# A change to a kernel

A Trainium2 kernel in raw Bass. Each change is traced through the code before it is run; then its result is given, and at the end why.

## The inputs

The reference program's inputs, by name, type and shape:

~~~text
x: float32 [1, 4096, 512]
ctx_1024: float32 [1, 3202, 512]
g_xattn: float32 [1]
g_ffn: float32 [1]
L0_xattn_w_sim: float32 [1536]
L0_xattn_b_sim: float32 [1]
L0_xattn_W_qv: float32 [2048, 512]
L0_xattn_b_qv: float32 [512]
L0_ffn_w_router: float32 [512, 8]
L0_ffn_b_router: float32 [8]
L0_ffn_w1: float32 [8, 512, 2048]
L0_ffn_b1: float32 [8, 2048]
L0_ffn_w2: float32 [8, 2048, 512]
L0_ffn_b2: float32 [8, 512]
~~~

## The kernel

This version passes the check below. Parts that the changes do not touch are left out, as marked.

~~~python
from contextlib import ExitStack
import concourse.bass as bass
from concourse import mybir
ALU = mybir.AluOpType
ACT = mybir.ActivationFunctionType
F32 = mybir.dt.float32
F16 = mybir.dt.float16
I32 = mybir.dt.int32
U32 = mybir.dt.uint32
AX = mybir.AxisListType
RMAX = bass.bass_isa.ReduceOp.max
P = 128
# ... lines 13 to 19 left out
class Steps:
    def __init__(self, eng, sem, call, per, start=0):
        self.eng, self.sem, self.per, self.n = eng, sem, per, 0
        self.base = call * per + start
    def step(self, instruction):
        instruction.then_inc(self.sem, 1)
        self.n += 1
        assert self.n <= self.per
    def wait(self):
        self.eng.wait_ge(self.sem, self.base + self.n)
    def link(self, instruction):
        self.step(instruction)
        self.wait()
# ... lines 33 to 38 left out
def cutter(arena):
    off = [0]
    def take(shape, dtype, at=None):
# ... lines 42 to 44 left out
        words = n * (2 if dtype == F16 else 4) // 4
        a = off[0] if at is None else at
        if at is None:
            off[0] += words
# ... lines 49 to 57 left out
    return take, off
def attention(nc, ps, arena, cst, x, ctx, w_sim, b_sim, feats, rows, hc_out):
    D = x.shape[1]
    KD = D // P
    NI, J = x.shape[0], ctx.shape[0]
    IB = 256
    NB = NI // IB
    QT = IB // P
    JT = -(-J // P)
    NP = JT // 2
    JR = J - (JT - 1) * P
    AHEAD = 5
    SLOTS = NP + AHEAD
    assert JT == 2 * NP
    take, off = cutter(arena)
    ctxT = take([2, KD, JT * P], F16)
    S = take([SLOTS, 2, IB], F32)
    at = off[0]
    ctxN = take([JT, 2, D], F16)
    raw = take([JT, D], F32, at)
    eT = take([2, 2, KD, IB], F16)
    qT = take([2, KD, IB], F16)
    prob = take([3, 2, 2, IB], F16)
# ... lines 81 to 84 left out
    R = take([IB], F32)
    wrow = take([IB], F32)
    dg = take([2, QT, P], F32)
    xs = take([QT, D], F32)
    eh = take([QT, 2, D], F16)
    es = take([KD, P], F32)
    ehs = take([2, IB], F32)
    at = off[0]
    hq = take([KD, IB], F32)
    ch = take([2, 2, D], F16, at)
    feat = take([2, 2, KD, IB], F16)
    e32 = take([KD, IB], F32)
    w1b = take([D], F32)
# ... lines 98 to 105 left out
    bs = take([1], F32)
    stats, mv, sd, rs = take([QT, 6], F32), take([QT, 2], F32), take([QT], F32), take([QT], F32)
    m2 = take([2, QT], F32)
    top, new, neg, rr, ws = (take([1], F32) for _ in range(5))
# ... lines 110 to 116 stand in the diff
    psT = [ps[:, 2 + h, :].bitcast(F16).rearrange("p (c i) -> p c i", i=P) for h in range(2)]
    psE = ps[:, 6, :].bitcast(F16).rearrange("p (c i) -> p c i", i=P)
    psL = ps[:, 6, 0:IB]
    psC = ps[:, 7, :]
    with ExitStack() as st:
        def sem(name):
            return st.enter_context(nc.semaphore(name))
# ... lines 124 to 132 left out
        x_loaded, ln_step, ln_sd, ln_hi, ln_t, et_ready, et_out, q_step, q_hi = (sem(s) for s in (
            "x_loaded", "ln_step", "ln_sd", "ln_hi", "ln_t", "et_ready", "et_out", "q_step", "q_hi"))
        qk_done, scores_ready, max_done, sub_done, exp_done, hi_done, p_ready, slot_free, av_done = (
            sem(s) for s in ("qk_done", "scores_ready", "max_done", "sub_done", "exp_done",
                             "hi_done", "p_ready", "slot_free", "av_done"))
        merge_done, mT_done, dg_step, mb_done, mb_ready, lsum_done, acc_step = (sem(s) for s in (
            "merge_done", "mT_done", "dg_step", "mb_done", "mb_ready", "lsum_done", "acc_step"))
# ... lines 140 to 144 left out
        LK = 5 * QT + 2
        QK = QT * (KD + 2)
        ACK, HK, EK, DK = KD + 1, 5, 2 * KD, 2 * QT + 2
        @block.sync
        def _(sp):
            def load_x(b):
                sp.dma_start(xs, x[bass.ds(b * IB, IB), :].rearrange("(q p) d -> p q d", p=P))\
                    .then_inc(x_loaded, 16)
            def store_e(b):
                sp.wait_ge(et_ready, QT * b + QT)
# ... lines 155 to 158 left out
            def store_f(c):
                sp.wait_ge(f_lo, KD * c + KD)
                sp.dma_start(feats[bass.ds(c, 1), :, 1:3, :].rearrange("o p f c -> (o p) (f c)"),
                             feat.rearrange("p f s k i -> p (f s k i)")).then_inc(f_out, 16)
# ... lines 163 to 174 stand in the diff
                                .then_inc(const_loaded, 16)
                    sp.dma_start(w1b, w_sim[0:D].partition_broadcast(P)).then_inc(const_loaded, 16)
                    sp.dma_start(bs, b_sim.partition_broadcast(P)).then_inc(const_loaded, 16)
            sp.wait_ge(tail_zero, 1)
# ... lines 179 to 182 left out
            for b in range(2):
                sp.wait_ge(ln_step, LK * (b + 1))
                load_x(b + 1)
                store_e(b)
            with sp.Fori(2, NB - 1) as b:
                sp.wait_ge(ln_step, LK * (b + 1))
                load_x(b + 1)
                store_e(b)
                store_f(b - 2)
            store_f(NB - 3)
            store_e(NB - 1)
            store_f(NB - 2)
            store_f(NB - 1)
            sp.wait_ge(rows_blank, 16)
        @block.gpsimd
        def _(pool):
            pool.memset(raw[:, JT - 1, :], 0.0).then_inc(tail_zero, 1)
            pool.memset(onesf, 1.0).then_inc(made, 1)
            pool.memset(identf, 0.0).then_inc(made, 1)
# ... lines 202 to 206 left out
            pool.iota(blank[:, D:D + 1].bitcast(U32), pattern=[[0, 1]], base=NI, channel_multiplier=0)\
                .then_inc(made, 1)
            pool.memset(pad[0:JR, :], 0.0).then_inc(made, 1)
            pool.affine_select(out=identf, in_=identf, compare_op=ALU.not_equal, fill=1.0, base=0,
# ... lines 211 to 216 left out
        def _(dve):
            def norm_stats(b):
                s = Steps(dve, ln_step, b, LK)
# ... lines 220 to 226 left out
            def norm(b):
                s = Steps(dve, ln_step, b, LK)
                s.n = 2 * QT
                dve.wait_ge(ln_sd, b + 1)
                s.link(dve.reciprocal(rs, sd))
                for q in range(QT):
                    s.step(dve.tensor_scalar(xs[:, q, :], xs[:, q, :], mv[:, q, 0:1], rs[:, q:q + 1],
                                             ALU.subtract, ALU.mult))
            def norm_lo(b):
                s = Steps(dve, ln_step, b, LK)
                s.n = 3 * QT + 1
                for q in range(QT):
                    dve.wait_ge(ln_hi, QT * b + q + 1)
                    s.step(dve.tensor_tensor(eh[:, q, 1, :], xs[:, q, :], eh[:, q, 0, :], ALU.subtract))
# ... lines 241 to 246 left out
            def query(b, q):
                s = Steps(dve, q_step, b, QK)
                s.n = q * (KD + 2)
                et = eT[:, bass.ds(b % 2, 1)].rearrange("p o s k i -> p (o s) k i")[:, :, :, q * P:(q + 1) * P]
                dve.wait_ge(et_ready, QT * b + q + 1)
                if q:
                    s.wait()
                s.link(dve.tensor_tensor(es, et[:, 0], et[:, 1], ALU.add))
# ... lines 255 to 260 stand in the diff
            def scale_of(s, sc, p2, m):
                s.link(dve.tensor_scalar(p2.bitcast(I32), m.bitcast(I32), EXPONENT, None, ALU.bitwise_and))
                s.link(dve.tensor_scalar(sc.bitcast(I32), p2.bitcast(I32), -1, float((254 + TOP) << 23),
                                         ALU.mult, ALU.add))
            def running_max(b, t):
                n = b * NP + t
                dve.wait_ge(scores_ready, n + 3)
                if t == 0:
                    dve.tensor_copy(M, slot_of(n)).then_inc(max_done, 1)
                else:
                    dve.wait_ge(max_done, n)
                    dve.tensor_tensor(M, M, slot_of(n), ALU.max).then_inc(max_done, 1)
# ... lines 273 to 291 left out
            def low_and_sum(a, first):
                dve.wait_ge(hi_done, a + 1)
                pr = prob[:, bass.ds(a % 3, 1)].rearrange("p o s h i -> p (o s) h i")
                dve.scalar_tensor_tensor(out=pr[:, 1], in0=slot_of(a), scalar=P_SCALE, in1=pr[:, 0],
                                         op0=ALU.mult, op1=ALU.subtract).then_inc(p_ready, 1)
                if first:
                    dve.tensor_copy(L, slot_of(a)).then_inc(slot_free, 1)
# ... lines 299 to 307 stand in the diff
                                         AX.X, ALU.max))
                s.link(dve.tensor_tensor(m2[:, 1, :], m2[:, 0, :], ew[:, bass.ds(c * QT, QT)], ALU.add))
                for n in range(2):
                    for q in range(QT):
                        s.step(dve.tensor_scalar(dg[:, n, q, :], identf, m2[:, n, q:q + 1], None, ALU.mult))
            def take_acc(c):
                s = Steps(dve, acc_step, c, ACK)
                dve.wait_ge(lsum_done, c + 1)
                s.link(dve.reciprocal(R, psL))
                dve.wait_ge(av_done, NP * (c + 1) + 3)
# ... lines 318 to 334 left out
            def pool_top(c):
                s = Steps(dve, hc_step, c, HK)
# ... lines 337 to 339 left out
            def pool_part(c, k):
                s = Steps(dve, e_step, c, EK)
                s.n = 2 * k
                et = eT[:, bass.ds(c % 2, 1)].rearrange("p o s k i -> p (o s) k i")
                if k:
                    s.wait()
                s.link(dve.tensor_tensor(e32[:, k, :], et[:, 0, k, :], et[:, 1, k, :], ALU.add))
                if k == 0:
                    dve.wait_ge(hc_w, 2 * c + 2)
                s.step(dve.tensor_tensor_reduce(out=Mc, in0=e32[:, k, :], in1=wrow, scale=1.0, scalar=0.0,
                                                op0=ALU.mult, op1=ALU.add, accum_out=hcp[:, k:k + 1]))
            def pool_update(c):
                s = Steps(dve, hc_step, c, HK)
                s.n = 3
                dve.wait_ge(e_step, EK * (c + 1))
                dve.tensor_copy(top, new)
                s.step(dve.scalar_tensor_tensor(out=hc, in0=hc, scalar=rr[:, 0:1], in1=hcp,
                                                op0=ALU.mult, op1=ALU.add))
# ... lines 358 to 371 stand in the diff
                    running_max(b, 1)
                low_and_sum(a0, True)
                pool_top(b - 1)
                if not last:
                    for t in range(2, AHEAD):
                        running_max(b, t)
                for t in range(NP):
                    if t + 1 < NP:
# ... lines 380 to 404 stand in the diff
            dve.memset(wtot, 0.0).then_inc(setup, 1)
            dve.wait_ge(made, 9)
            dve.tensor_copy(ident, identf).then_inc(setup, 1)
# ... lines 408 to 410 left out
            s = Steps(dve, setup, 0, 11)
# ... lines 412 to 419 left out
            norm(0)
            norm_lo(0)
            for g in range(GROUPS):
                dve.wait_ge(ctx_loaded[g], 16)
                dve.tensor_reduce(cmax[:, g * GT:(g + 1) * GT], raw[:, g * GT:(g + 1) * GT, :], AX.X, ALU.max,
                                  apply_absolute_value=True)
# ... lines 426 to 431 stand in the diff
            dve.wait_ge(setup, 12)
            s = Steps(dve, g_step, 0, 7)
            s.step(dve.tensor_reduce(gmax, cmax, AX.X, ALU.max))
# ... lines 435 to 441 left out
            for t in range(NP):
                if t + 1 < NP:
                    split_pair(t + 1)
                if t >= 1:
                    running_max(0, t - 1)
                if t == 1:
                    norm_stats(1)
                if t == 3:
                    norm(1)
                if t == 4:
                    norm_lo(1)
# ... lines 453 to 458 stand in the diff
            iteration(NB - 1, norms=False)
            iteration(NB, last=True, norms=False)
            take_acc(NB - 1)
            for k in range(KD):
                products(NB - 1, k)
                lows(NB - 1, k)
        @block.scalar
        def _(act):
# ... lines 467 to 474 left out
            def turned(t):
                act.wait_ge(ct_done, 2 * t + 3)
                act.copy(ctxT[:, :, :, 2 * t * P:(2 * t + 1) * P],
                         psT[0].rearrange("p (s k) i -> p s k i", s=2)).then_inc(ct_act, 1)
            def norm_sd(b):
                act.wait_ge(ln_step, LK * b + 2 * QT)
                act.activation(sd, mv[:, :, 1], ACT.Sqrt, bias=lneps[:, 0:1], scale=1 / LN_SCALE ** 2)\
                   .then_inc(ln_sd, 1)
            def norm_hi(b):
# ... lines 484 to 497 stand in the diff
                act.wait_ge(q_step, QK * b + (KD + 2) * q + KD + 1)
                act.copy(qT[:, 0, :, q * P:(q + 1) * P], es).then_inc(q_hi, 1)
            def scores(b, t):
                n = b * NP + t
                act.wait_ge(qk_done, n + 1)
                act.wait_ge(slot_free, n + 1)
                slot = S[:, bass.ds(n % SLOTS, 1)].rearrange("p o h i -> p (o h) i")
                bank = psS[:, bass.ds(n % 2, 1)].rearrange("p o h i -> p (o h) i")
                if t < NP - 1:
                    act.activation(slot, bank, ACT.Identity, bias=zero[:, 0:1], scale=sinv[:, 0:1])\
                       .then_inc(scores_ready, 1)
                else:
                    act.activation(slot[:, 0, :], bank[:, 0, :], ACT.Identity, bias=zero[:, 0:1], scale=sinv[:, 0:1])
                    act.activation(slot[:, 1, :], bank[:, 1, :], ACT.Identity, bias=pad[:, 0:1], scale=sinv[:, 0:1])\
                       .then_inc(scores_ready, 1)
# ... lines 513 to 520 left out
            def high_hq(c, k):
                if k == 0:
                    act.wait_ge(acc_step, ACK * (c + 1))
                    act.wait_ge(f_out, 16 * (c + 1))
                act.copy(feat[:, 0, 0, k, :], hq[:, k, :]).then_inc(f_hi, 1)
            def high_eh(c, k):
                act.wait_ge(f_eh, KD * c + k + 1)
# ... lines 528 to 537 stand in the diff
                probabilities(a0 + 1)
                if not last:
                    for t in range(2, AHEAD):
                        scores(b, t)
                act.wait_ge(hc_step, HK * (b - 1) + 3)
                act.activation(rr, top, ACT.Exp, bias=neg[:, 0:1]).then_inc(hc_w, 1)
                act.activation(wrow, Mb[:, 1, :], ACT.Exp, bias=neg[:, 0:1], accum_out=ws).then_inc(hc_w, 1)
# ... lines 545 to 569 stand in the diff
            split_pair(0)
            for t in range(NP):
                if t + 1 < NP:
                    split_pair(t + 1)
                turned(t)
                if t >= 1:
                    scores(0, t - 1)
                if t == 2:
# ... lines 578 to 585 stand in the diff
            iteration(1, first=True)
            with act.Fori(2, NB - 1) as b:
                iteration(b)
            iteration(NB - 1, norms=False)
            iteration(NB, last=True, norms=False)
            for k in range(KD):
                high_hq(NB - 1, k)
# ... lines 593 to 607 stand in the diff
                    if t:
                        pe.wait_ge((ct_act, ct_dve)[h], t)
                    for s in range(2):
                        for k in range(KD):
                            mm = pe.transpose(psT[h][:, s * KD + k, :], ch[:, h, s, k * P:(k + 1) * P], ident)
                    mm.then_inc(ct_done, 1)
            def scores(b, t):
                n = b * NP + t
                pe.wait_ge(scores_ready, n + 1)
                for h in range(2):
                    out = psS[:, bass.ds(n % 2, 1), h, :].rearrange("p o i -> p (o i)")
                    for k in range(KD):
                        for s, r in ((0, 0), (0, 1), (1, 0)):
                            mm = pe.matmul(out, ctxT[:, s, k, (2 * t + h) * P:(2 * t + h + 1) * P], qT[:, r, k, :],
                                           start=(k == 0 and s + r == 0), stop=(k == KD - 1 and s == 1))
                mm.then_inc(qk_done, 1)
            def products(b, t):
                a = (b - 1) * NP + t
                pe.wait_ge(p_ready, a + 1)
                for h in range(2):
                    for k in range(KD):
                        for s, r in ((0, 0), (0, 1), (1, 0)):
                            mm = pe.matmul(
                                psA[:, k, :], ctxN[:, 2 * t + h, s, k * P:(k + 1) * P],
                                prob[:, bass.ds(a % 3, 1), r, h, :].rearrange("p o i -> p (o i)"),
                                start=(t + h + s + r == 0), stop=(t == NP - 1 and h == 1 and s == 1))
                mm.then_inc(av_done, 1)
            def sums(c):
                pe.wait_ge(slot_free, SLOTS + NP * (c + 1))
# ... lines 637 to 656 stand in the diff
                    pe.wait_ge(acc_step, ACK * (b - 1))
                if first:
                    pe.wait_ge(c_kept, JT)
                for t in range(NP):
# ... lines 661 to 672 stand in the diff
                    turn_ctx(t + 1)
                pe.wait_ge(ct_act, t + 1)
                pe.wait_ge(ct_dve, t + 1)
# ... lines 676 to 683 stand in the diff
            iteration(NB - 1, norms=False)
            iteration(NB, last=True, norms=False)
            sums(NB - 1)
def merge_and_route(nc, ps, arena, cst, x, w_qv, b_qv, g_x, g_f, w_r, b_r, feats, rows, x1_out, hc_in):
    D = x.shape[1]
    KD = D // P
    NI = x.shape[0]
    IB = 256
    NB, QT = NI // IB, IB // P
# ... lines 693 to 695 left out
    FT = 3 * KD
# ... lines 697 to 699 left out
    Wt = take([FT, 2, D], F16)
    ft = [take([3, 2, KD, IB], F16) for _ in range(2)]
    W = take([4 * KD, D], F32)
    x2 = [take([QT, D], F32) for _ in range(2)]
    xn = take([QT, D], F32)
    row = [take([QT, ROW], F32) for _ in range(2)]
    halves = [r.bitcast(F16) for r in row]
    xT = take([QT, 2, KD, P], F16)
    bqb, brb = take([D], F32), take([E], F32)
    wr, wrs = take([KD, E], F32), take([KD, 2, E], F16)
# ... lines 710 to 712 left out
    cY, cR, tx, tf, rw = (take([1], F32) for _ in range(5))
# ... lines 714 to 724 left out
    mask = take([QT, E], F16)
    count = take([E], F32)
    base, pos, ohp = take([QT, E], F32), take([QT, E], F32), take([2, QT, E], F32)
    pk, kp, dst, away = (take([2, QT], F32) for _ in range(4))
    dsti = [take([2, QT], U32) for _ in range(2)]
    wk, wsum, wi = take([2, QT], F32), take([QT], F32), take([QT], F32)
    tri, ones = take([P], F16), take([P], F16)
    trif = take([P], F32)
# ... lines 733 to 739 stand in the diff
        def sem(name):
            return st.enter_context(nc.semaphore(name))
        w_loaded, p_loaded, made, mx_done, mx_all, prep, w_hi, w_lo, t_done = (sem(s) for s in (
            "w_loaded", "p_loaded", "made2", "mx_done", "mx_all", "prep", "w_hi", "w_lo", "t_done"))
# ... lines 744 to 746 left out
        y_done, y_step, sd_done, hi_done, turned, xt_ready, logits, e_done, r_step, counted = (sem(s) for s in (
            "y_done", "y_step", "sd_done", "row_hi", "turned", "xt_ready", "logits", "e_done", "r_step",
# ... lines 749 to 752 left out
        YK = 2 * QT + 2 * QT + 1 + 2 * QT
# ... lines 754 to 756 left out
        def _(sp):
# ... lines 758 to 763 left out
            def load(b, v):
                sp.dma_start(ft[v].rearrange("p f s k i -> p (f s k i)"),
                             feats[bass.ds(b, 1)].rearrange("o p f c -> (o p) (f c)")).then_inc(f_loaded[v], 16)
                sp.dma_start(x2[v], x[bass.ds(b * IB, IB), :].rearrange("(q p) d -> p q d", p=P))\
                    .then_inc(x_loaded[v], 16)
            def store(b, v, n):
                sp.wait_ge(y_step, YK * b + 2 * QT)
                apart(sp, sp_passed)
                sp.dma_start(x1_out[bass.ds(b * IB, IB), :].rearrange("(q p) d -> p q d", p=P), x2[v])\
# ... lines 773 to 777 left out
            with sp.Fori(0, NB // 2 - 1) as n:
                for v in range(2):
                    store(2 * n + v, v, n)
                    sp.wait_ge(y_step, YK * (2 * n + v + 1))
                    apart(sp, sp_passed)
                    sp.wait_ge(y_done, QT * (2 * n + v + 1))
                    load(2 * n + v + 2, v)
            for v in range(2):
                store(NB - 2 + v, v, NB // 2 - 1)
        @block.gpsimd
        def _(pool):
# ... lines 789 to 800 left out
            with pool.Fori(0, NB // 2) as n:
# ... lines 802 to 813 left out
        def _(dve):
            def y_part(b, v, q):
                s = Steps(dve, y_step, b, YK)
                s.n = 2 * q
                dve.wait_ge(y_done, QT * b + q + 1)
                s.link(dve.tensor_tensor(x2[v][:, q, :], x2[v][:, q, :], bqb, ALU.add))
                s.step(dve.scalar_tensor_tensor(out=x2[v][:, q, :], in0=psY[:, q, :], scalar=cY[:, 0:1],
                                                in1=x2[v][:, q, :], op0=ALU.mult, op1=ALU.add))
            def norm_part(b, v, n):
                s = Steps(dve, y_step, b, YK)
                s.n = 2 * QT
                s.wait()
                for q in range(QT):
                    s.step(dve.bn_stats(stats[:, q, :], x2[v][:, q, :]))
# ... lines 828 to 833 left out
                for q in range(QT):
                    s.step(dve.tensor_scalar(xn[:, q, :], x2[v][:, q, :], mv[:, q, 0:1], rs[:, q:q + 1],
                                             ALU.subtract, ALU.mult))
                for q in range(QT):
                    dve.wait_ge(hi_done, QT * b + q + 1)
                    s.step(dve.tensor_tensor(halves[v][:, q, D:2 * D], xn[:, q, :], halves[v][:, q, 0:D], ALU.subtract))
                assert s.n == YK
            def route_1(c):
                s = Steps(dve, r_step, c, RK)
# ... lines 843 to 864 left out
            def route_2(c, v, n):
                s = Steps(dve, r_step, c, RK)
# ... lines 867 to 888 left out
                info = row[v][:, :, D:D + 4]
# ... lines 890 to 902 left out
            s = Steps(dve, prep, 0, 40)
# ... lines 904 to 930 left out
            s.step(dve.tensor_scalar(cY, up2, tx[:, 0:1], 2.0 ** -TOP, ALU.mult, ALU.mult))
# ... lines 932 to 936 left out
            for v in range(2):
                s.step(dve.memset(row[v][:, :, D:D + 4], 0.0))
            ready = s.n
            s.wait()
            for k in range(FT):
                dve.wait_ge(w_hi, k + 1)
                dve.scalar_tensor_tensor(out=Wt[:, k, 1, :], in0=W[:, k, :], scalar=sc3[:, k // KD:k // KD + 1],
                                         in1=Wt[:, k, 0, :], op0=ALU.mult, op1=ALU.subtract).then_inc(w_lo, 1)
            def body(b, v, n, routed=True):
                dve.wait_ge(x_loaded[v], 16 * (n + 1))
                y_part(b, v, 0)
                if routed:
                    route_1(b - 1)
                y_part(b, v, 1)
                norm_part(b, v, n)
                if routed:
                    route_2(b - 1, 1 - v, n if v else n - 1)
            body(0, 0, 0, routed=False)
            body(1, 1, 0)
            with dve.Fori(1, NB // 2) as n:
                body(2 * n, 0, n)
                body(2 * n + 1, 1, n)
            route_1(NB - 1)
            route_2(NB - 1, 1, NB // 2 - 1)
        @block.scalar
        def _(act):
# ... lines 963 to 965 left out
            for k in range(FT):
                if k == 0:
                    act.wait_ge(prep, 17 + KD)
                act.mul(Wt[:, k, 0, :], W[:, k, :], sc3[:, k // KD:k // KD + 1]).then_inc(w_hi, 1)
            def body(b, v, n, routed=True):
                if routed:
# ... lines 972 to 978 stand in the diff
                act.activation(sd, mv[:, :, 1], ACT.Sqrt, bias=lneps[:, 0:1], scale=1 / LN_SCALE ** 2)\
                   .then_inc(sd_done, 1)
                act.wait_ge(row_free[v], n + 1)
                for q in range(QT):
                    act.wait_ge(y_step, YK * b + 4 * QT + 2 + q)
                    act.copy(halves[v][:, q, 0:D], xn[:, q, :]).then_inc(hi_done, 1)
# ... lines 985 to 991 stand in the diff
            body(0, 0, 0, routed=False)
            body(1, 1, 0)
            with act.Fori(1, NB // 2) as n:
                body(2 * n, 0, n)
                body(2 * n + 1, 1, n)
# ... lines 997 to 1024 stand in the diff
                                           start=(k + s + r == 0), stop=(k == KD - 1 and s == 1))
                mm.then_inc(logits, 1)
            def counts(c):
                pe.wait_ge(r_step, RK * c + R1)
                pe.matmul(psK[:, 0:QT, :], tri, mask, start=True, stop=True)
# ... lines 1030 to 1039 stand in the diff
            body(0, 0, 0, routed=False)
            body(1, 1, 0)
# ... lines 1042 to 1048 stand in the diff
    KD, KF = D // P, F // P
    CAP = rows.shape[0] // E
    ST = CAP // P
    HALF = CAP // 2
# ... lines 1053 to 1055 left out
    take, off = cutter(arena)
    hT = take([KF, 2, CAP], F16)
    XT = take([2, KD, CAP], F16)
    Xr = take([ST, ROW], F32)
    Xh = Xr.bitcast(F16)
    h32 = [take([CAP], F32) for _ in range(2)]
    w1s = take([2, KD * F], F16)
    raw = take([KD * F], F32)
    w2s = take([2, KF * D], F16)
    b2b = take([D], F32)
    o32 = [take([D], F32) for _ in range(2)]
    oa = [take([D], F32) for _ in range(2)]
# ... lines 1068 to 1073 left out
    ident, identf = cst["ident"], cst["identf"]
    psH = ps[:, 0:4, 0:HALF].rearrange("p (v h) i -> p v h i", h=2)
    psO = ps[:, 4:6, :]
    psX = ps[:, 6, :].bitcast(F16).rearrange("p (c i) -> p c i", i=P)
    psB = ps[:, 7, 0:P]
    with ExitStack() as st:
        def sem(name):
            return st.enter_context(nc.semaphore(name))
# ... lines 1082 to 1084 left out
        x_loaded, x_turned, xt_ready, a_step = (sem(s) for s in ("rows_loaded", "x_turned", "xt3_ready", "a_step"))
# ... lines 1086 to 1092 left out
        def _(sp):
            def load_w(u, e, second):
                for c in range(4):
                    if second:
                        src = w2[bass.ds(e, 1), c * (F // 4):(c + 1) * (F // 4), :]\
                            .rearrange("o (j p) d -> p (o j) d", p=P)
                        dst = raw.rearrange("p (j d) -> p j d", d=D)[:, c * (KF // 4):(c + 1) * (KF // 4), :]
# ... lines 1100 to 1156 left out
        def _(dve):
            def max_part(u, c, second):
                dve.wait_ge(raw_loaded[c], 16 * (u + 1))
                n = KD * F // 4
                s = Steps(dve, mx_step, u, 5)
# ... lines 1162 to 1167 left out
            def scales(u, second):
                s = Steps(dve, s_step, u, SK)
# ... lines 1170 to 1178 left out
                else:
                    s.step(dve.tensor_scalar(s1.bitcast(I32), wp2.bitcast(I32), -1, float((254 + TOP) << 23),
                                             ALU.mult, ALU.add))
                    s.link(dve.scalar_tensor_tensor(out=hb, in0=mw, scalar=float(D), in1=mb, op0=ALU.mult,
# ... lines 1183 to 1194 left out
            def weights_of(e):
                s = Steps(dve, a_step, e, AK)
                info = Xr[:, :, D:D + 4]
# ... lines 1198 to 1203 left out
            def keep_weights(e):
                s = Steps(dve, a_step, e, AK)
# ... lines 1206 to 1260 left out
        def _(act):
# ... lines 1262 to 1267 left out
            def turned(e, t):
                act.wait_ge(x_turned, ST * e + t + 1)
                act.copy(XT[:, :, :, t * P:(t + 1) * P], psX.rearrange("p (s k) i -> p s k i", s=2))\
                   .then_inc(xt_ready, 1)
# ... lines 1272 to 1308 left out
        def _(pe):
            def turn(e, t):
                if t:
                    pe.wait_ge(xt_ready, ST * e + t)
                else:
                    pe.wait_ge(x_loaded, 16 * (e + 1))
                for s in range(2):
                    for k in range(KD):
                        mm = pe.transpose(psX[:, s * KD + k, :], Xh[:, t, s * D + k * P:s * D + (k + 1) * P], ident)
                mm.then_inc(x_turned, 1)
            def layer_1(e):
                pe.wait_ge(xt_ready, ST * (e + 1))
                pe.wait_ge(s_lo, CH * (2 * e + 1))
                for f in range(KF):
# ... lines 1323 to 1325 left out
                    for k in range(KD):
                        for s, r in ((0, 0), (0, 1), (1, 0)):
                            for h in range(2):
                                mm = pe.matmul(psH[:, f % 2, h, :], w1s[:, s, k * F + f * P:k * F + (f + 1) * P],
                                               XT[:, r, k, h * HALF:(h + 1) * HALF],
                                               start=(k + s + r == 0), stop=(k == KD - 1 and s == 1))
                    mm.then_inc(h_done, 1)
            def layer_2(e, more=True):
                pe.wait_ge(s_lo, CH * (2 * e + 2))
                for t in range(ST):
# ... lines 1336 to 1340 left out
                    for f in range(KF):
                        if t == 0:
                            pe.wait_ge(h_lo, e * KF + f + 1)
                        for s, r in ((0, 0), (0, 1), (1, 0)):
                            mm = pe.matmul(psO[:, t % 2, :], hT[:, f, s, t * P:(t + 1) * P],
                                           w2s[:, r, f * D:(f + 1) * D],
                                           start=(f + s + r == 0), stop=(f == KF - 1 and s == 1))
                    mm.then_inc(o_done, 1)
            pe.wait_ge(b1_loaded, 16)
            pe.transpose(psB, b1n, identf).then_inc(b1_turned, 1)
# ... lines 1351 to 1357 left out
def gated_layer(nc, x, ctx, g_x, g_f, w_sim, b_sim, w_qv, b_qv, w_r, b_r, w1, b1, w2, b2, out):
    x, ctx, out = (a.rearrange("o n d -> (o n) d") for a in (x, ctx, out))
    NI, D = x.shape
    E = w_r.shape[1]
    CAP = max(1, int(1.25 * NI / E))
    ROW = D + 4
    with ExitStack() as st:
        def sbuf(name, shape, dtype):
            return st.enter_context(nc.sbuf_tensor(name, shape, dtype))[:]
        arena = sbuf("arena", [P, 52400], F32)
        cst = {"ident": sbuf("ident", [P, P], F16), "identf": sbuf("identf", [P, P], F32),
               "onesf": sbuf("onesf", [P, P], F32)}
        pooled = sbuf("pooled", [P, 8], F32)
        hc = {"hc": pooled[:, 0:4], "wtot": pooled[:, 4:5], "ctx_inv": pooled[:, 5:6], "ctx_scale": pooled[:, 6:7]}
        ps = st.enter_context(nc.psum_tensor("ps", [P, 8, 512], F32))
        feats = nc.dram_tensor("feats", [NI // 256, P, 3, 2048], F16, kind="Internal").ap()
        rows = nc.dram_tensor("rows", [E * CAP, ROW], F32, kind="Internal").ap()
        attention(nc, ps, arena, cst, x, ctx, w_sim, b_sim, feats, rows, hc)
        merge_and_route(nc, ps, arena, cst, x, w_qv, b_qv, g_x, g_f, w_r, b_r, feats, rows, out, hc)
        experts(nc, ps, arena, cst, w1, b1, w2, b2, rows, out)
# ... lines 1378 to 1393 left out
~~~

## The check

Each version is built for the chip and then run in the instruction-level simulator with its race detector on. The run must end, and the outputs must be finite and agree with the reference within bounds. A version can fail by a data race, a semaphore race, a deadlock, NaN or inf, wrong values, a read of memory that it has not written, or a refusal by the build. The simulator fills memory that was never written with NaN and refuses most reads of bytes that still belong to an earlier tile. The race detector takes semaphore waits and drains, with what follows from them, as order. Queue order serves between TensorE's matmuls and transposes, except in the row-tile case below; on another engine it does not order a compute instruction's write after an earlier compute instruction's read, whatever the distance. It also counts as data races, when nothing orders them, two engines on one PSUM bank and 32-partition quadrant, reads included; two matmuls from different row tiles of one tiling mode into one bank and quadrant; and two Pool instructions in which different Q7 cores both read or both write the same 16 partitions, the cores being counted from each operand's start partition. A wait on an engine's compute instruction covers its earlier compute instructions. Most reads of SBUF or PSUM bytes last written under another tensor's name are refused, padding included.

## Change 1, to the kernel above

~~~diff
--- before.py
+++ after.py
@@ -110,7 +110,7 @@
     hcp = take([KD], F32)
     lneps = take([1], F32)
     blank = take([rows.shape[1]], F32)
-    ident, identf, onesf = cst["ident"], cst["identf"], cst["onesf"]
+    print("USED", off[0]); ident, identf, onesf = cst["ident"], cst["identf"], cst["onesf"]
     hc, wtot, cinv_g, cscale_g = hc_out["hc"], hc_out["wtot"], hc_out["ctx_inv"], hc_out["ctx_scale"]
     psS = ps[:, 0:2, :].rearrange("p s (h i) -> p s h i", h=2)
     psA = ps[:, 2:6, 0:IB]
@@ -163,12 +163,12 @@
                 sp.wait_ge(f_out, 16 * c + 32)
                 apart(sp, sp_passed)
             sp.sem_inc(f_out, 16)
+            load_x(0)
             for g in range(GROUPS):
                 sp.dma_start(raw[:, g * GT:(g + 1) * GT, :],
                              ctx[g * GT * P:(g + 1) * GT * P, :].rearrange("(j p) d -> p j d", p=P))\
                     .then_inc(ctx_loaded[g], 16)
                 if g == 0:
-                    load_x(0)
                     with nc.allow_non_contiguous_dma("two columns of w_sim, once"):
                         for n in (1, 2):
                             sp.dma_start(wcol[:, n - 1, :], w_sim[n * D:(n + 1) * D].rearrange("(k p) -> p k", p=P))\
@@ -255,6 +255,9 @@
                 for k in range(KD):
                     s.step(dve.tensor_scalar(es[:, k, :], es[:, k, :], wq[:, 1, k:k + 1], wq[:, 0, k:k + 1],
                                              ALU.mult, ALU.add))
+            def query_lo(b, q):
+                s = Steps(dve, q_step, b, QK)
+                s.n = q * (KD + 2) + KD + 1
                 dve.wait_ge(q_hi, QT * b + q + 1)
                 s.step(dve.tensor_tensor(qT[:, 1, :, q * P:(q + 1) * P], es, qT[:, 0, :, q * P:(q + 1) * P],
                                          ALU.subtract))
@@ -299,9 +302,10 @@
                 else:
                     dve.wait_ge(slot_free, SLOTS + a)
                     dve.tensor_tensor(L, L, slot_of(a), ALU.add).then_inc(slot_free, 1)
-            def maxima(c):
+            def merge_maxima(c):
                 dve.wait_ge(max_done, NP * (c + 1))
                 dve.tensor_tensor(Mc, M[:, 0, :], M[:, 1, :], ALU.max).then_inc(merge_done, 1)
+            def maxima(c):
                 dve.wait_ge(mT_done, c + 1)
                 s = Steps(dve, dg_step, c, DK)
                 s.link(dve.tensor_reduce(m2[:, 0, :], psC[:, 0:IB].rearrange("p (q i) -> p q i", q=QT),
@@ -358,14 +362,16 @@
                 s.link(dve.scalar_tensor_tensor(out=wtot, in0=wtot, scalar=rr[:, 0:1], in1=ws,
                                                 op0=ALU.mult, op1=ALU.add))
             def iteration(b, first=False, last=False, norms=True):
-                maxima(b - 1)
-                if not first:
+                if first:
+                    merge_maxima(0)
+                    maxima(0)
+                else:
                     take_acc(b - 2)
-                if not last:
-                    running_max(b, 0)
                 dve.wait_ge(mb_ready, b)
                 a0 = NP * (b - 1)
                 subtract(a0)
+                if not last:
+                    running_max(b, 0)
                 subtract(a0 + 1)
                 subtract(a0 + 2)
                 if not last:
@@ -380,25 +386,33 @@
                         low_and_sum(a0 + t + 1, False)
                     if t + 3 < NP:
                         subtract(a0 + t + 3)
-                    if not last and t + AHEAD < NP:
-                        running_max(b, t + AHEAD)
                     if not first and t < KD:
                         products(b - 2, t)
                     if not first and 1 <= t <= KD:
                         lows(b - 2, t - 1)
-                    if KD <= t < 2 * KD:
-                        pool_part(b - 1, t - KD)
-                    if t == 2 * KD:
+                    if 1 <= t <= KD:
+                        pool_part(b - 1, t - 1)
+                    if t == KD + 1:
                         pool_update(b - 1)
                     if norms:
-                        if t == 1:
+                        if t == 0:
                             norm_stats(b + 1)
+                        if t == 2:
+                            norm(b + 1)
                         if t == 4:
-                            norm(b + 1)
-                        if t == 5:
                             norm_lo(b + 1)
-                        if 11 <= t < 11 + QT:
-                            query(b + 1, t - 11)
+                    if not last:
+                        if t == 8:
+                            merge_maxima(b)
+                        if t == 10:
+                            maxima(b)
+                    if norms:
+                        if t in (8, 11):
+                            query(b + 1, (t - 8) // 3)
+                        if t in (10, 12):
+                            query_lo(b + 1, (t - 10) // 2)
+                    if not last and t + AHEAD < NP:
+                        running_max(b, t + AHEAD)
             dve.sem_inc(slot_free, SLOTS)
             dve.memset(top, NEVER).then_inc(setup, 1)
             dve.memset(hc, 0.0).then_inc(setup, 1)
@@ -426,6 +440,7 @@
                 if g == 0:
                     for q in range(QT):
                         query(0, q)
+                        query_lo(0, q)
             dve.wait_ge(tail_loaded, 16)
             dve.tensor_reduce(cmax[:, JT - 1:JT], raw[:, JT - 1, :], AX.X, ALU.max,
                               apply_absolute_value=True).then_inc(setup, 1)
@@ -453,6 +468,7 @@
             running_max(0, NP - 1)
             for q in range(QT):
                 query(1, q)
+                query_lo(1, q)
             iteration(1, first=True)
             with dve.Fori(2, NB - 1) as b:
                 iteration(b)
@@ -484,14 +500,13 @@
                 for q in range(QT):
                     act.wait_ge(ln_step, LK * b + 2 * QT + 2 + q)
                     act.copy(eh[:, q, 0, :], xs[:, q, :]).then_inc(ln_hi, 1)
-            def norm_turned(b, old):
-                if old:
+            def norm_turned(b, q, old):
+                if old and q == 0:
                     act.wait_ge(et_out, 16 * (b - 1))
                     act.wait_ge(e_step, EK * (b - 1))
                 et = eT[:, bass.ds(b % 2, 1)].rearrange("p o s k i -> p (o s k) i")
-                for q in range(QT):
-                    act.wait_ge(ln_t, QT * b + q + 1)
-                    act.copy(et[:, :, q * P:(q + 1) * P], psE).then_inc(et_ready, 1)
+                act.wait_ge(ln_t, QT * b + q + 1)
+                act.copy(et[:, :, q * P:(q + 1) * P], psE).then_inc(et_ready, 1)
             def query_hi(b, q, old):
                 if old and q == 0:
                     act.wait_ge(qk_done, NP * b)
@@ -528,10 +543,12 @@
                 act.copy(feat[:, 1, 0, k, :], ehs[:, k % 2, :]).then_inc(f_hi, 1)
             def iteration(b, first=False, last=False, norms=True):
                 a0 = NP * (b - 1)
-                if not last:
+                if first:
                     scores(b, 0)
                 act.wait_ge(mb_done, b)
                 act.copy(Mb, psC.rearrange("p (n i) -> p n i", n=2)).then_inc(mb_ready, 1)
+                if not first and not last:
+                    scores(b, 0)
                 probabilities(a0)
                 if not last:
                     scores(b, 1)
@@ -545,25 +562,26 @@
                 for t in range(NP):
                     if t + 2 < NP:
                         probabilities(a0 + t + 2)
-                    if not last and t + AHEAD < NP:
-                        scores(b, t + AHEAD)
                     if not first and t < KD:
                         high_hq(b - 2, t)
                         high_eh(b - 2, t)
                     if norms:
-                        if t == 2:
+                        if t == 1:
                             norm_sd(b + 1)
-                        if t == 4:
+                        if t == 3:
                             norm_hi(b + 1)
-                        if t == 9:
-                            norm_turned(b + 1, True)
-                        if 11 <= t < 11 + QT:
-                            query_hi(b + 1, t - 11, True)
+                        if t in (6, 10):
+                            norm_turned(b + 1, (t - 6) // 4, True)
+                        if t in (9, 12):
+                            query_hi(b + 1, (t - 9) // 3, True)
+                    if not last and t + AHEAD < NP:
+                        scores(b, t + AHEAD)
             act.sem_inc(scores_ready, 2)
             act.wait_ge(made, 9)
             norm_sd(0)
             norm_hi(0)
-            norm_turned(0, False)
+            for q in range(QT):
+                norm_turned(0, q, False)
             for q in range(QT):
                 query_hi(0, q, False)
             act.wait_ge(g_step, 7)
@@ -578,8 +596,8 @@
                     norm_sd(1)
                 if t == 4:
                     norm_hi(1)
-                if t == 6:
-                    norm_turned(1, False)
+                if t in (6, 7):
+                    norm_turned(1, t - 6, False)
             scores(0, NP - 1)
             for q in range(QT):
                 query_hi(1, q, True)
@@ -593,15 +611,14 @@
                 high_eh(NB - 1, k)
         @block.tensor
         def _(pe):
-            def turn_e(b):
-                for q in range(QT):
-                    pe.wait_ge(ln_step, LK * b + 3 * QT + 2 + q)
-                    if q:
-                        pe.wait_ge(et_ready, QT * b + q)
-                    for s in range(2):
-                        for k in range(KD):
-                            mm = pe.transpose(psE[:, s * KD + k, :], eh[:, q, s, k * P:(k + 1) * P], ident)
-                    mm.then_inc(ln_t, 1)
+            def turn_e(b, q):
+                pe.wait_ge(ln_step, LK * b + 3 * QT + 2 + q)
+                if q:
+                    pe.wait_ge(et_ready, QT * b + q)
+                for s in range(2):
+                    for k in range(KD):
+                        mm = pe.transpose(psE[:, s * KD + k, :], eh[:, q, s, k * P:(k + 1) * P], ident)
+                mm.then_inc(ln_t, 1)
             def turn_ctx(t):
                 for h in range(2):
                     pe.wait_ge(c_lo, 2 * t + h + 1)
@@ -637,20 +654,25 @@
                 for h in range(2):
                     mm = pe.matmul(psL, onesf, L[:, h, :], start=(h == 0), stop=(h == 1))
                 mm.then_inc(lsum_done, 1)
-            def iteration(b, first=False, last=False, norms=True):
-                pe.wait_ge(merge_done, b)
+            def turn_maxima(c):
+                pe.wait_ge(merge_done, c + 1)
                 for q in range(QT):
                     mm = pe.transpose(psC[:, q * P:(q + 1) * P], Mc[:, q * P:(q + 1) * P], identf)
                 mm.then_inc(mT_done, 1)
+            def spread_maxima(c):
+                pe.wait_ge(dg_step, DK * (c + 1))
+                pe.matmul(psC, onesf, dg.rearrange("p n q i -> p (n q i)"), start=True, stop=True)\
+                  .then_inc(mb_done, 1)
+            def iteration(b, first=False, last=False, norms=True):
+                if first:
+                    turn_maxima(0)
+                else:
+                    sums(b - 2)
                 if not last:
                     pe.wait_ge(q_step, QK * (b + 1))
                     scores(b, 0)
-                pe.wait_ge(dg_step, DK * b)
-                pe.matmul(psC, onesf, dg.rearrange("p n q i -> p (n q i)"), start=True, stop=True)\
-                  .then_inc(mb_done, 1)
-                if not first:
-                    sums(b - 2)
-                if not last:
+                    if first:
+                        spread_maxima(0)
                     for t in range(1, AHEAD):
                         scores(b, t)
                 if not first:
@@ -661,12 +683,18 @@
                     products(b, t)
                     if not last and t + AHEAD < NP:
                         scores(b, t + AHEAD)
-                    if norms and t == 8:
-                        turn_e(b + 1)
+                    if norms and t in (5, 7):
+                        turn_e(b + 1, (t - 5) // 2)
+                    if not last:
+                        if t == 9:
+                            turn_maxima(b)
+                        if t == 12:
+                            spread_maxima(b)
             pe.sem_inc(av_done, 3)
             pe.sem_inc(ct_done, 2)
             pe.wait_ge(setup, 4)
-            turn_e(0)
+            for q in range(QT):
+                turn_e(0, q)
             turn_ctx(0)
             for t in range(NP):
                 if t + 1 < NP:
@@ -676,8 +704,8 @@
                 if t == 0:
                     pe.wait_ge(q_step, QK)
                 scores(0, t)
-                if t == 5:
-                    turn_e(1)
+                if t in (5, 6):
+                    turn_e(1, t - 5)
             iteration(1, first=True)
             with pe.Fori(2, NB - 1) as b:
                 iteration(b)
@@ -733,7 +761,7 @@
     ident = cst["ident"]
     hc, wtot, cinv, cscale = hc_in["hc"], hc_in["wtot"], hc_in["ctx_inv"], hc_in["ctx_scale"]
     psY = ps[:, 0:2, :]
-    psR = ps[:, 2, :].bitcast(F16).rearrange("p (c i) -> p c i", i=P)
+    psR = [ps[:, n, :].bitcast(F16).rearrange("p (c i) -> p c i", i=P) for n in (2, 5)]
     psG = ps[:, 3, 0:QT * E].rearrange("p (i e) -> p i e", e=E)
     psK = ps[:, 4, 0:2 * QT * E].rearrange("p (n e) -> p n e", e=E)
     with ExitStack() as st:
@@ -972,7 +1000,7 @@
                     c = b - 1
                     for q in range(QT):
                         act.wait_ge(turned, QT * c + q + 1)
-                        act.copy(xT[:, q].rearrange("p s k i -> p (s k) i"), psR).then_inc(xt_ready, 1)
+                        act.copy(xT[:, q].rearrange("p s k i -> p (s k) i"), psR[q]).then_inc(xt_ready, 1)
                     act.wait_ge(r_step, RK * c + 3)
                     act.activation(ex, lg, ACT.Exp).then_inc(e_done, 1)
                 act.wait_ge(y_step, YK * b + 4 * QT)
@@ -985,7 +1013,7 @@
             def tail(c):
                 for q in range(QT):
                     act.wait_ge(turned, QT * c + q + 1)
-                    act.copy(xT[:, q].rearrange("p s k i -> p (s k) i"), psR).then_inc(xt_ready, 1)
+                    act.copy(xT[:, q].rearrange("p s k i -> p (s k) i"), psR[q]).then_inc(xt_ready, 1)
                 act.wait_ge(r_step, RK * c + 3)
                 act.activation(ex, lg, ACT.Exp).then_inc(e_done, 1)
             act.wait_ge(made, 5)
@@ -997,28 +1025,28 @@
             tail(NB - 1)
         @block.tensor
         def _(pe):
-            def merge(b, v, q, first=False):
-                if not first:
+            def merge(b, v, q, part, first=False):
+                if not first and part == 0:
                     pe.wait_ge(y_step, YK * (b - 1) + 2 * q + 2)
-                for k in range(FT):
+                for k in range(part * FT // 2, (part + 1) * FT // 2):
                     if first:
                         pe.wait_ge(w_lo, k + 1)
                     for s, r in ((0, 0), (0, 1), (1, 0)):
                         mm = pe.matmul(psY[:, q, :], ft[v][:, k // KD, s, k % KD, q * P:(q + 1) * P], Wt[:, k, r, :],
                                        start=(k + s + r == 0), stop=(k == FT - 1 and s == 1))
-                mm.then_inc(y_done, 1)
-            def router(c, v):
-                for q in range(QT):
-                    pe.wait_ge(y_step, YK * c + 4 * QT + 2 + QT + q + 1 - 1)
-                    if q:
-                        pe.wait_ge(xt_ready, QT * c + q)
+                if part == 1:
+                    mm.then_inc(y_done, 1)
+            def turn_rows(c, v):
+                for q in range(QT):
+                    pe.wait_ge(y_step, YK * c + 5 * QT + 2 + q)
                     for s in range(2):
                         for k in range(KD):
-                            mm = pe.transpose(psR[:, s * KD + k, :], halves[v][:, q, s * D + k * P:s * D + (k + 1) * P],
-                                              ident)
+                            mm = pe.transpose(psR[q][:, s * KD + k, :],
+                                              halves[v][:, q, s * D + k * P:s * D + (k + 1) * P], ident)
                     mm.then_inc(turned, 1)
-                for q in range(QT):
-                    pe.wait_ge(xt_ready, QT * c + q + 1)
+            def router(c):
+                pe.wait_ge(xt_ready, QT * (c + 1))
+                for q in range(QT):
                     for k in range(KD):
                         for s, r in ((0, 0), (0, 1), (1, 0)):
                             mm = pe.matmul(psG[:, q, :], xT[:, q, s, k, :], wrs[:, k, r, :],
@@ -1030,10 +1058,14 @@
                 pe.matmul(psK[:, QT:2 * QT, :], ones, mask, start=True, stop=True).then_inc(counted, 1)
             def body(b, v, n, routed=True):
                 pe.wait_ge(f_loaded[v], 16 * (n + 1))
-                merge(b, v, 0, first=not routed)
+                merge(b, v, 0, 0, first=not routed)
+                merge(b, v, 0, 1, first=not routed)
                 if routed:
-                    router(b - 1, 1 - v)
-                merge(b, v, 1, first=not routed)
+                    turn_rows(b - 1, 1 - v)
+                merge(b, v, 1, 0, first=not routed)
+                if routed:
+                    router(b - 1)
+                merge(b, v, 1, 1, first=not routed)
                 if routed:
                     counts(b - 1)
             pe.wait_ge(prep, 24 + KD)
@@ -1042,7 +1074,8 @@
             with pe.Fori(1, NB // 2) as n:
                 body(2 * n, 0, n)
                 body(2 * n + 1, 1, n)
-            router(NB - 1, 1)
+            turn_rows(NB - 1, 1)
+            router(NB - 1)
             counts(NB - 1)
 def experts(nc, ps, arena, cst, w1, b1, w2, b2, rows, out):
     E, D, F = w1.shape
~~~

### Trace

1. Hunks in order.
- `print("USED", off[0])`: build time only.
- SP: `load_x(0)` goes ahead of the ctx groups (xs, x_loaded).
- DVE `query` splits off `query_lo` (es, qT, q_hi, q_step).
- `maxima` splits off `merge_maxima` (M, Mc, merge_done, psC, dg_step).
- DVE `iteration` is reordered: `take_acc`, `running_max`, pool parts, norms, queries, and maxima for block b at t = 8 and 10.
- ACT: `norm_turned` takes a q (psE bank 6, eT, et_ready); `scores(b, 0)` follows the Mb copy; new trip numbers.
- PE: `turn_e` takes a q; `turn_maxima` and `spread_maxima` (psC bank 7) move to the end of the trip; `sums(b - 2)` (psL bank 6) moves to the front.
- Second kernel: psR becomes two banks, 2 and 5; `merge` is split in parts; `turn_rows` and `router` are separated.

2. Size of NP. `KD` is 4, since hc is `pooled[:, 0:4]` and D = KD * 128 = 512. `query_lo` at t = 12 needs NP >= 13, as did the former `11 <= t < 11 + QT`. Space in words: ctxT 1024·NP, S 512·(NP + 5), ctxN 1024·NP, so 2560·NP + 2560. The other printed arrays (eT, qT, prob, R, wrow, dg, xs, eh, es, ehs, hq, feat, e32, w1b, blank) add about 13.8k, and M, L, Mc, Mb, whose lines are left out, add about 1.8k by their use. NP = 14 gives about 54.0k, above 52400. So NP = 13, trips t = 0..12.

3. `load_x(0)` first: xs has no earlier reader, and x_loaded gets its 16 in the same order. Closed. The print changes no instruction.

4. `query_lo`. For q = 0: query at t = 8 ends at step 5, `s.n = 0 + KD + 1 = 5`, and query_lo at t = 10 makes step 6 after q_hi. For q = 1 at t = 11, `s.wait()` waits for q_step base + 6, which covers query_lo's read of es and, through q_hi, ACT's. query_lo(1) at t = 12 follows q_hi from ACT at t = 12. The counts still make QK = 12. ACT's `query_hi` at t = 9 waits `qk_done, NP * b`, met by scores(b, 12) on PE at t = 7. No cycle here.

5. Maxima for block b. `merge_maxima(b)` at t = 8 waits `max_done, NP * (c + 1)`; running_max(b, 12) stands at the end of t = 7. Mc was last used by pool_part at t = 1..4, and `pool_update` waits for all of e_step at t = 5. PE transposes at t = 9 into psC, whose ACT reader raised mb_ready, awaited by DVE at the head of the trip, before merge_done. `spread_maxima` at t = 12 waits dg_step from DVE's t = 10. Does the next Mb copy overrun a subtract? The last subtract is at t = 9, ahead of maxima on DVE, and mb_done follows that. Closed.

6. Deadlock through the norms: norm_lo at DVE t = 4, turn_e q = 0 at PE t = 5, norm_turned q = 0 at ACT t = 6, turn_e q = 1 at PE t = 7 (it waits `et_ready, QT * b + q`), norm_turned q = 1 at ACT t = 10, query q = 1 at DVE t = 11. Each step needs only earlier trips of the others; scores(b, 12) on PE at t = 7 precedes turn_e. No circle.

7. Bank 6 holds both `psE` and `psL = ps[:, 6, 0:IB]`. psE covers the whole 2 KiB, psL its first 1 KiB. In the old order PE ran `pe.wait_ge(q_step, QK * (b + 1))` and scores(b, 0) before `sums(b - 2)`. That wait covered both queries of block b, which wait et_ready for both halves. Now the code is `else: sums(b - 2)` first, and the q_step wait comes after. Question: what now orders ACT's read of psE for block b, q = 1, before the psL matmuls?

8. Trace for b = 2, whose preceding trip is iteration 1. ACT at t = 10 issues probabilities(a0 + 12), then `norm_turned(2, 1, True)`, which reads psE and raises et_ready to 6. PE in iteration 2 runs sums(0), behind `pe.wait_ge(slot_free, SLOTS + NP * (c + 1))`, that is SLOTS + 13. The thirteenth increment is low_and_sum(a0 + 12), on DVE at t = 11 (t + 1 = 12 < 13). It stands ahead of `query(2, 1)`, which is also at t = 11 but later in the body. So slot_free can reach its value before DVE waits et_ready >= 6.

9. Other chains into PE at that point.
- low_and_sum(a0 + 12) waits hi_done for the pair that ACT handled at the head of its t = 10, before norm_turned. The line that raises hi_done is left out, but it belongs to that pair.
- DVE's last waits on q_hi and et_ready before it are query_lo(2, 0) on q_hi >= 5 (ACT t = 9) and query(2, 0) on et_ready >= 5, the first half only.
- products(1, 12) on PE waits p_ready, from that same low_and_sum.
- spread_maxima(1) waits dg_step from DVE's t = 10.
- turn_e(2, 1) at PE t = 7 waits et_ready 5 and is what feeds the read.
- PE's last scores_ready wait is for scores(1, 12) at t = 7.

None covers ACT's copy for q = 1. TensorE queue order orders only PE's own transposes.

10. The result is a PE write to bank 6, all quadrants, against an ACT read of the same bank and bytes, with nothing between them. The Trainium skill's PSUM page says a TensorE write and a ScalarE read on one bank and quadrant at once collide and that the hardware does not arbitrate. The pattern repeats for each b in the loop, and in iteration NB - 1, whose block was turned in the trip before. For b = NB no norm preceded it.

11. Reverse direction: take_acc's reciprocal reads psL early in the DVE trip, and turn_e at t = 5 waits ln_step from later DVE work. Ordered.

12. Second kernel: psR[1] in bank 5 is not in the printed use of any other tensor there. turn_rows(c + 1) rewrites psR after router(c), which waited `xt_ready, QT * (c + 1)`. psY's accumulation for q = 1 is split around router, but psG is in bank 3. The y_step count 5·QT + 2 + q equals the old expression. Closed.

13. Weighing: the waits form no cycle, and the printed new names have their bytes written before use. The unordered pair in bank 6 exists on every schedule, since no semaphore chain links it, so the forecast is a data race on psE against psL, first between sums(0) and the second half of block 2's turn.

Verdict before the run: it fails with a data race (chance of passing: 6 in 100).

### Result

The version failed with a data race.

~~~text
PsumBankConflict: PSUM bank conflict (core 0): PE WRITE(ps) and the earlier Activation READ(ps) both use PSUM bank 6, partitions 0-31, and nothing orders them: the earlier instruction is Activation instruction #116 and engine PE is only synchronized with Activation instructions through #115.
Prior Instruction I-2279 : ACT TensorCopy wait:S[ln_t]>=6 out=[dt.float16@arena_set+71808:[[104800, 128], [256, 8], [1, 128]]] in=[dt.float16@ps_set+6144:[[8192, 128], [1, 1024]]]  update:S[et_ready]++1
Current Instruction I-4622 :  PE Matmult wait:S[slot_free]>=R[PE_tmp_4619] out=[dt.float32@ps_set+3072:[[4096, 128], [1, 256]]] in=[dt.float32@arena_set+41728:[[52400, 128], [1, 256]], dt.float32@onesf_set:[[128, 128], [1, 128]]] start_tensor_calc=True stop_tensor_calc=False tile_size=(128, 128) tile_position=(0, 0) 
~~~

## Trying a fix

Step 8 found this: Activation #116 is norm_turned(2, 1) raising et_ready to 6, and the PE Matmult waiting only on slot_free is sums(0), writing psL in bank 6. A repair must put et_ready >= QT * (b + 1) before sums(b - 2), except for the last block.

~~~diff
--- before.py
+++ after.py
@@ -668,4 +668,6 @@
                     turn_maxima(0)
                 else:
+                    if not last:
+                        pe.wait_ge(et_ready, QT * (b + 1))
                     sums(b - 2)
                 if not last:
~~~

For b = 2 the new wait is et_ready >= 6, exactly the second copy of block 2, so bank 6 is free before psL is written. ACT reaches that copy at t = 10 of the previous trip, fed by PE at t = 7, so no cycle forms. iteration(NB) has no new turn and is excused, since NB - 1 was already covered. The remaining risk is a different fault hidden behind this one, in reordered left-out DVE code or the second kernel. Chance of passing: 83 in 100.

The patched version passed the check.

The run confirms that the new `et_ready` wait closes the race and the check found no second fault behind it; the patched version was not run on a chip. The patch cures the fault and keeps `sums(b - 2)` at the front. It gives up only the overlap of `sums` with the second copy. "A repair must put et_ready" is too narrow: the q_step wait placed ahead of `sums` would also do, since `query` waits et_ready.

## Why change 1 failed

The deciding rule, in the message and on the Trainium skill's PSUM page, is that two engines on one bank and quadrant need an order, whatever name the bytes carry. Before the change `pe.wait_ge(q_step, QK * (b + 1))` stood ahead of `sums` and gave that order. A chip is exposed too: by that page an overlap raises PSUM_COLLISION and corrupts data. Whether the two overlap in time there is not run.

The trace in hindsight. Steps 7 to 9 decided it and hold: the moved wait, then the slot_free chain that ends one ACT instruction before the copy. The message holds the slot_free count in a register and does not print the et_ready value; its eT address, 71808 halves, fits NP = 13. The last remark of step 6 is too wide: scores(b, 12) precedes only turn_e for q = 1 at t = 7, since turn_e for q = 0 stands at t = 5, ahead of it; its finding of no circle still holds. Step 9 rested on the left-out line that raises hi_done; "through #115" supports it. Step 2 took M, L, Mc and Mb by their use. The failing run stopped in the first kernel and left step 12 open. The patched version keeps the second kernel's hunks and passes, which bears out step 12 under this check.

To carry over. When a block of matmuls is moved ahead of a semaphore wait, check which reads and writes of the same PSUM bank and quadrant by other engines that wait was covering, also through another tensor name on that bank.
